# A change to a kernel

A Trainium2 kernel in raw Bass. Each change is traced through the code before it is run; then its result is given, and at the end why.

## The inputs

From the reference program:

~~~python
kernel_name = 'mk_xattn_ffn_d2_seqx_r4_1d46a8'
~~~

The reference program's inputs, by name, type and shape:

~~~text
x: float32 [2, 1024, 256]
ctx_1024: float32 [2, 77, 256]
fside_1x1xSxS2_0: float32 [1, 1, 1024, 77]
mask_BxSxS2_if1: int32 [2, 1024, 77]
L0_xattn_Wq: float32 [256, 256]
L0_xattn_Wk: float32 [256, 256]
L0_xattn_Wv: float32 [256, 256]
L0_xattn_Wo: float32 [256, 256]
L0_ffn_router_w: float32 [32, 256]
L0_ffn_router_bias: float32 [32]
L0_ffn_gate_w: float32 [32, 128, 256]
L0_ffn_up_w: float32 [32, 128, 256]
L0_ffn_down_w: float32 [32, 256, 128]
L0_ffn_sgate_w: float32 [512, 256]
L0_ffn_sup_w: float32 [512, 256]
L0_ffn_sdown_w: float32 [256, 512]
L1_xattn_Wq: float32 [256, 256]
L1_xattn_bq: float32 [256]
L1_xattn_Wk: float32 [256, 256]
L1_xattn_bk: float32 [256]
L1_xattn_Wv: float32 [256, 256]
L1_xattn_bv: float32 [256]
L1_xattn_Wo: float32 [256, 256]
L1_xattn_bo: float32 [256]
L1_ffn_gate_w: float32 [8, 256]
L1_ffn_gate_b: float32 [8]
L1_ffn_expert_bias: float32 [8]
L1_ffn_w1: float32 [8, 256, 1024]
L1_ffn_b1: float32 [8, 1024]
L1_ffn_w2: float32 [8, 1024, 256]
L1_ffn_b2: float32 [8, 256]
~~~

## The kernel

This version passes the check below. Parts that the changes do not touch are left out, as marked.

~~~python
from contextlib import ExitStack
import concourse.bass as bass
import numpy as np
from concourse import mybir
F32 = mybir.dt.float32
BF16 = mybir.dt.bfloat16
I32 = mybir.dt.int32
U32 = mybir.dt.uint32
ALU = mybir.AluOpType
ACT = mybir.ActivationFunctionType
AX = mybir.AxisListType
P = 128
B, S, D = 2, 1024, 256
S2 = 77
N = B * S
NT = N // P
# ... lines 17 to 21 left out
H, DH = 16, 16
HG = 4
NG = H // HG
PC = (H * S2 + P - 1) // P
LASTROWS = H * S2 - (PC - 1) * P
VC = DH + 1
E0, TOPK, F0 = 32, 4, 128
FS = 512
# ... lines 30 to 34 left out
TILES0 = (N * TOPK - E0) // P + E0
# ... lines 36 to 41 left out
HEAD0 = [P * c // S2 for c in range(PC)]
# ... lines 43 to 48 stand in the diff
def need(eng, sem, n):
    if not isinstance(n, int) or n > 0:
# ... lines 51 to 53 left out
def turns(tiles, v, n=4):
    return (tiles - v + n - 1) // n
def build(nc, A):
    ctx = ExitStack()
    with ctx:
        def sb(name, shape, dt=F32):
            return ctx.enter_context(nc.sbuf_tensor(name, shape, dt))
        def sem(name):
            return ctx.enter_context(nc.semaphore(name))
        def cut(region, at, shape, dt=F32):
            n = int(np.prod(shape))
            words = n if dt in (F32, I32, U32) else (n + 1) // 2
            v = region[:, at:at + words]
            if dt != F32:
                v = v.bitcast(dt)
            if len(shape) > 1:
                names = "abcd"[:len(shape)]
                v = v.rearrange(f"p ({' '.join(names)}) -> p {' '.join(names)}",
                                **dict(zip(names, shape)))
            return v, at + words
        v_rows = [nc.dram_tensor(f"v_rows{l}", (B, H * S2, DH), F32).ap() for l in range(2)]
        xn_d = [nc.dram_tensor(f"normed{l}", (N, D), F32).ap() for l in range(2)]
# ... lines 76 to 78 left out
        R2 = sb("R2", [P, E1 * FC1 * D])
        X = sb("X", [P, NT * D])
        U = sb("U", [P, UW])
        gu_w, _ = cut(R1, 0, (KC, E0, 2 * F0))
# ... lines 83 to 87 left out
        sgu_w, o = cut(R2, o, (KC, 2 * FS))
        sdown_w, o = cut(R2, o, (FS // P, D))
# ... lines 90 to 92 left out
        kbd, vbd, bias = [None, None], [None, None], [None, None]
        kbd[0], o = cut(R2, o, (B * KC, HG, S2))
        vbd[0], o = cut(R2, o, (B * PC, 3 * VC))
        bias[0], o = cut(R2, o, (TB, S2))
        assert o <= E1 * FC1 * D
        w2_w, _ = cut(R2, 0, (E1, FC1, D))
        x, _ = cut(X, 0, (NT, D))
# ... lines 100 to 104 left out
        bias[1], o = cut(U, o, (NT, S2))
        temp_at = o
# ... lines 107 to 110 left out
        yg, _ = cut(R1, 2 * KC * F1, (NYG * TOPK, D))
# ... lines 112 to 138 left out
        b2_b, _ = cut(R1, 2 * KC * F1 + NYG * TOPK * D, (E1, D))
# ... lines 140 to 150 left out
        hs = [None, None]
        o = temp_at
        hs[0], o = cut(U, o, (FS,))
        hs[1], o = cut(U, o, (FS,))
        th, o = cut(U, o, (FS,))
        hsT, o = cut(U, o, (FS // P, P))
# ... lines 157 to 175 left out
        ident = sb("ident", [P, P])
        tri = sb("tri", [P, P], BF16)
        ones16 = sb("ones16", [P, P], BF16)
        iota = sb("iota", [P, P])
        iota_e = iota[:, 0:E0]
        iota16 = sb("iota16", [P, P], BF16)
# ... lines 182 to 194 left out
        xT = sb("xT", [P, KC, P])
        xrT = sb("xrT", [P, KC, P])
# ... lines 197 to 206 left out
        m8 = [sb(f"m8_{i}", [P, 8]) for i in range(2)]
# ... lines 208 to 216 stand in the diff
        for i in range(4):
# ... lines 218 to 224 left out
        tile_i, o = cut(R2, o, (NT * TOPK,), I32)
        row_i, o = cut(R2, o, (NT * TOPK,), I32)
# ... lines 227 to 236 stand in the diff
        er, o = cut(U, o, (NT,))
        rk = sb("rk", [P, NT * TOPK])[:, :]
# ... lines 239 to 242 left out
        idx_all = sb("idx_all", [P, PLAN0], I32)
# ... lines 244 to 249 left out
        plan_e = sb("plan_e", [1, PLAN0], I32)
        y0 += [xr[0][:, :], xr[1][:, :]]
# ... lines 252 to 258 stand in the diff
        phases = [0]
        def phase_barrier(eng, k):
            eng.drain().then_inc(phase_end, 1)
            eng.wait_ge(phase_end, 5 * k)
# ... lines 263 to 271 left out
        bias_in = [sem("bias0_in"), sem("bias1_in")]
# ... lines 273 to 288 left out
        AT, ATL = Sems("at"), [Sems(f"at{l}", gath=NYG) for l in range(2)]
        RT, RTL = Sems("rt", saved=2), [Sems("rt0"), Sems("rt1")]
        R0, R1S = RTL
        SH = Sems("sh", rows=4, gu_mm=2)
        EX = [Sems("ex0", gath=NXG, out=4), Sems("ex1", gath=4, gath3=2, out=4)]
        block = ctx.enter_context(nc.Block())
        place = [0]
# ... lines 296 to 307 left out
        def par(j, n=2):
            return (place[0] + j) % n
        def attention_steps(step, last=NT + 2):
# ... lines 311 to 325 stand in the diff
            steps(eng, step, -5, E1, PLAN1 - 8, TILES1 - 1, 4)
        def load_expert(eng, regs, i, v, ne):
            if isinstance(i, int) and i < E1 and ne == E1:
# ... lines 329 to 339 left out
        def on(t, j, tiles=NT):
            return not isinstance(t, int) or 0 <= t + j < tiles
# ... lines 342 to 358 left out
        def _(sp):
# ... lines 360 to 374 left out
            sp.dma_start(sdown_w, A["sdown"]).then_inc(shared_in, 16)
            for name in ("Wk", "Wv", "Wq", "Wo"):
                sp.dma_start(attn_w[1][name], A[f"L1_{name}"]).then_inc(attn_in[1], 16)
# ... lines 378 to 384 stand in the diff
                e = bass.ds(k * EP, EP)
                save_rows(sp, 0, 2 * k, 0)
                sp.dma_start(gu_w[:, :, e, :], A["gu"][:, :, e, :]).then_inc(experts0_in, 16)
# ... lines 388 to 399 left out
            sp.dma_start(down_w[:, E0 - EP:, :], A["down"][:, E0 - EP:, :]).then_inc(experts0_in, 16)
            sp.wait_ge(RT["xt_mm"], NT)
            for u in range(2):
# ... lines 403 to 411 stand in the diff
                sp.wait_ge(EX[0]["y"], i + 1)
                sp.dma_start(y_d[bass.ds(i * P, P), :], y0[par(0, 4)]).then_inc(EX[0]["out"][par(0, 4)], 16)
# ... lines 414 to 420 stand in the diff
                             x[:, bass.ds(t, 1), :].rearrange("p a n -> p (a n)")).then_inc(RTL[1]["x_saved"], 16)
# ... lines 422 to 427 stand in the diff
                            sp.wait_ge(AT[(None, "q_mm", "pv_mm", "ot_mm")[g]], NT + t + (None, 5, 3, 3)[g])
# ... lines 429 to 438 left out
            def first_weights(i):
                if on(i, 0, TILES1):
# ... lines 441 to 443 left out
                    need(sp, EX[1]["h_mm"], 2 * (i - 1))
# ... lines 445 to 451 stand in the diff
            tri_f = chosen[:, 0:2 * P // E0, :].rearrange("p t e -> p (t e)").bitcast(F32)
            pool.dma_start(tri_f, A["tri"]).then_inc(tri_in, 16)
            pool.wait_ge(tri_in, 16)
            nc.gpsimd.tensor_copy(tri[:, :], tri_f)
            def attention(l):
                T, TL = AT, ATL[l]
                def step(t):
# ... lines 459 to 493 left out
            pool.wait_ge(R0["idx_all"], 1)
            for i in range(TILES0):
# ... lines 496 to 502 stand in the diff
                pool.wait_ge(RT["saved"][u], 16 * NT)
            pool.wait_ge(R1S["x_saved"], 16 * NT)
            pool.wait_ge(R0["idx_all"], 2)
# ... lines 506 to 508 left out
            def rows(i):
# ... lines 510 to 518 left out
            for s in range(-4, TILES1):
# ... lines 520 to 523 left out
                if on(s, 0, TILES1):
# ... lines 525 to 531 stand in the diff
            act.wait_ge(kv_w_in, 32)
            act.dma_start(x[:, FIRST:, :], A["x"][:, FIRST:, :]).then_inc(x_rest_in, 16)
# ... lines 534 to 540 left out
            def attention(l):
# ... lines 542 to 557 left out
                def step(t):
# ... lines 559 to 562 left out
                    if on(t, 2):
# ... lines 564 to 569 stand in the diff
                        ins = exps(t, n, 0)
# ... lines 571 to 595 left out
                    if on(t, 0):
                        act.wait_ge(T["ot_mm"], n + 1)
                        act.activation(oT[:, :, :].rearrange("p c n -> p (c n)"), bank[7][:, 0:D],
                                       ACT.Copy).then_inc(T["ot"], 1)
# ... lines 600 to 608 stand in the diff
                T, n = AT, 2 * NT - 1
                act.wait_ge(T["pt_mm"], 3 * n + 2)
                act.activation(pT[:, 4:8, :].rearrange("p c n -> p (c n)"), bank[6][:, :], ACT.Copy).then_inc(T["pt"], 1)
# ... lines 612 to 615 left out
                act.activation(oT[:, :, :].rearrange("p c n -> p (c n)"), bank[7][:, 0:D], ACT.Copy).then_inc(T["ot"], 1)
                for m in (n, n + 1):
# ... lines 618 to 638 stand in the diff
                if on(s, 3, TILES0):
                    act.wait_ge(X0["xt_mm"], s + 4)
# ... lines 641 to 645 left out
                if on(s, 2, TILES0):
                    act.wait_ge(X0["h_mm"], s + 3)
                    need(act, X0["h"], s + 1)
                    act.activation(th0[u], bank[2 + u][:, 0:F0], ACT.Silu).then_inc(X0["th"], 1)
# ... lines 650 to 656 stand in the diff
            act.activation(list1, bank[0][:, 0:P], ACT.Copy).then_inc(R1S["listed"], 1)
            X1 = EX[1]
            def experts1(s):
# ... lines 660 to 666 left out
                if on(s, 1, TILES1):
# ... lines 668 to 670 left out
                    for c in range(FC1 // 2):
                        ins = act.activation(hT1[v][:, c, :], bank[1 + 2 * v][:, c * P:(c + 1) * P], ACT.Relu,
# ... lines 673 to 679 stand in the diff
        def _(pe):
            def keep_busy(n, b=7):
                for _ in range(n):
                    pe.matmul(bank[b][:, :], ones16[:, :], ones16[:, 0:1].to_broadcast([P, 512]), start=True, stop=True)
# ... lines 684 to 686 left out
            def kv_v_mm(l):
                K, W = KV, attn_w[l]
                if l == 0:
                    pe.wait_ge(kv_w_in, 32)
                else:
                    pe.wait_ge(attn_in[1], 16 * 6)
                for b in range(B):
                    for c in range(KC):
                        mm = pe.matmul(kv_v[l][b], ctxT[:, c, b * S2:(b + 1) * S2], W["Wv"][:, c, :],
                                       start=(c == 0), stop=(c == KC - 1))
                    mm.then_inc(K["v_mm"], 1)
            def kv_k_mm(l):
                K, W = KV, attn_w[l]
                if l == 1:
                    pe.wait_ge(K["v_sb"], 2 * B)
                for m in range(KC):
                    for c in range(KC):
                        mm = pe.matmul(kv_k[l][m], W["Wk"][:, c, m * P:(m + 1) * P], ctxT[:, c, :],
                                       start=(c == 0), stop=(c == KC - 1))
                    mm.then_inc(K["k_mm"], 1)
# ... lines 707 to 709 left out
            def attention(l):
# ... lines 711 to 748 left out
                def weigh(t, n):
# ... lines 750 to 752 left out
                    for c in range(PC):
                        if c in (0, 4, 8):
                            pe.wait_ge(T["pt"], 3 * n + c // 4 + 1)
                        rows = P if c < PC - 1 else LASTROWS
# ... lines 757 to 782 left out
                def step0(t):
# ... lines 784 to 804 left out
                    if on(t, 2):
                        if t == -2:
                            pe.wait_ge(KV["v_sb"], B)
                            pe.wait_ge(KV["k_bd"], B * KC)
# ... lines 809 to 815 stand in the diff
# ... lines 816 to 821 left out
# ... lines 822 to 828 stand in the diff
                    n, u = t + NT, par(0)
                    TL = ATL[1]
# ... lines 831 to 833 left out
                    if on(t, 2):
# ... lines 835 to 840 stand in the diff
                        pe.wait_ge(T["ot"], n)
                    if on(t, -3):
                        pe.wait_ge(TL["chosen"], t - 2)
# ... lines 844 to 866 left out
                    if on(t, -1):
                        pe.wait_ge(RT["xn"], n)
                        if on(t, 2):
# ... lines 870 to 877 stand in the diff
                def turned(c, dst):
                    rows = min(P, H * S2 - c * P)
                    return pe.transpose(dst[0:rows, :], sc[u][:, c * P:c * P + rows], ident[:, :])
                def pv(c):
                    rows = P if c < PC - 1 else LASTROWS
# ... lines 883 to 963 left out
            def ranks():
                dst = bank[7][:, :].rearrange("p (t e) -> p t e", t=NT)
                pe.wait_ge(RT["planned"], 1)
                pe.matmul(dst, tri[:, :], chosen[:, :, :], start=True, stop=True, skip_group_check=True)
                for t in range(NT - 1):
                    mm = pe.matmul(dst[:, t + 1:, :], ones16[:, :],
                                   chosen[:, t:t + 1, :].to_broadcast([P, NT - 1 - t, E0]),
# ... lines 971 to 977 stand in the diff
                                   stop=(t == NT - 1))
# ... lines 979 to 985 stand in the diff
# ... lines 986 to 1003 left out
            def pick_rows1():
# ... lines 1005 to 1067 stand in the diff
            pe_experts = [pe.alloc_register(f"pe_expert{i}") for i in range(8)]
            def experts0(s):
# ... lines 1070 to 1091 left out
                if on(s, 0, TILES0):
# ... lines 1093 to 1095 left out
                    pe.matmul(bank[6 + u][:, 0:D], hT0[u], down_w[:, bass.ds(e, 1), :].rearrange("p a n -> p (a n)"),
                              start=True, stop=True).then_inc(X0["dn_mm"], 1)
                if on(s, 5, PLAN0) and (s + 5) % 4 == 0 or s == -3:
# ... lines 1099 to 1113 stand in the diff
            X1 = EX[1]
            pe.wait_ge(w2_in, 16 * 4 * E1)
            def experts1(s):
# ... lines 1117 to 1137 left out
                if on(s, 0, TILES1):
# ... lines 1139 to 1142 left out
                    for c in range(FC1):
                        if c == 0:
                            pe.wait_ge(X1["h"], s + 1)
                        if c == FC1 // 2:
                            pe.wait_ge(X1["ht"], s + 1)
                        mm = pe.matmul(bank[6 + u][:, 0:D], hT1[u][:, c, :],
                                       w2_w[:, bass.ds(e, 1), c, :].rearrange("p a n -> p (a n)"),
# ... lines 1150 to 1156 stand in the diff
                return (t + j) % TB
# ... lines 1158 to 1170 left out
            def values_of_ctx1():
                K = KV
                dve.memset(vf, 0.0).then_inc(K["vf_zero"], 1)
                dve.wait_ge(attn_in[1], 16 * 6)
                dve.tensor_scalar(bq4[:, :], bqk[:, 0, :], DH ** -0.5, None, ALU.mult).then_inc(K["bq"], 1)
                for b in range(B):
                    dve.wait_ge(K["v_mm"], 2 * B)
                    dve.tensor_tensor(v_sb[0:S2, b, :], kv_v[1][b], bv_b[0:S2, :], ALU.add).then_inc(K["v_sb"], 1)
            def keys(l):
                K = KV
                dve.wait_ge(consts_in, 16 * CONSTS)
                for m in range(KC):
                    dve.wait_ge(K["k_mm"], 2 * KC if l else m + 1)
                    if m:
                        dve.wait_ge(K["k_bd"], B * (KC * l + m))
                    dve.tensor_scalar(k_sb, kv_k[l][m], bqk[:, 1, m:m + 1] if l else 0.0, None,
                                      ALU.add).then_inc(K["k_sb"], 1)
                    dve.wait_ge(K["k_sb"], KC * l + m + 1)
                    for b in range(B):
                        dve.tensor_tensor(kbd[l][:, b * KC + m],
                                          k_sb[:, b * S2:(b + 1) * S2].unsqueeze(1).to_broadcast([P, HG, S2]),
                                          mask_k[:, :].unsqueeze(2).to_broadcast([P, HG, S2]),
                                          ALU.mult).then_inc(K["k_bd"], 1)
            def values(l, lo, hi):
                K = KV
                dve.wait_ge(K["v_back"], 16 * 2 * B * (l + 1))
                for i in range(lo, hi):
                    c = i % PC
                    v4 = vbd[l][:, i, :].rearrange("p (j d) -> p j d", j=3)
                    dve.tensor_tensor(v4[:, :, 0:DH], vf[:, i:i + 1, :].to_broadcast([P, 3, DH]),
# ... lines 1201 to 1210 stand in the diff
                    dve.tensor_tensor(rb[1][:, 0, :], rb[1][:, 0, :], rb[1][:, 1, :], ALU.add).then_inc(
                        RTL[1]["bias"], 1)
                    dve.wait_ge(RTL[1]["bias"], 1)
# ... lines 1214 to 1236 left out
                def step(t):
                    n = t + NT * l
                    ne, nk = (E0, E1)[l], (TOPK, 1)[l]
                    w, m = par(-2), n - 1
                    if l == 0 and isinstance(t, int) and t == -2:
                        keys(0)
                        dve.wait_ge(bias_in[0], 32)
                        dve.wait_ge(route_in[0], 32)
                    if l == 0 and isinstance(t, int) and t == -1:
                        values(0, 0, PC)
                    if l == 0 and isinstance(t, int) and t == 1:
# ... lines 1248 to 1253 left out
                        dve.tensor_tensor(ohr1, bank[7][:, RK1:RK1 + E1], oh1[par(-3)], ALU.mult).then_inc(TL["ohr"], 1)
# ... lines 1255 to 1293 left out
                    if l == 1 and on(t, -3):
                        dve.wait_ge(TL["rank"], t - 2)
                        dve.scalar_tensor_tensor(out=slot[:, bass.ds(t - 3, 1)], in0=ef[:, bass.ds(t - 3, 1)],
                                                 scalar=float(N), in1=rk[:, 0:1], op0=ALU.mult,
                                                 op1=ALU.add).then_inc(TL["slot"], 1)
# ... lines 1299 to 1304 stand in the diff
                                          ALU.is_equal).then_inc(TL["chosen"], 1)
# ... lines 1306 to 1353 left out
                    elif l == 1 and on(t, 4):
# ... lines 1355 to 1363 stand in the diff
                T, TL, n = AT, ATL[1], 2 * NT - 1
# ... lines 1365 to 1369 left out
                    dve.tensor_tensor(ohr1, bank[b][:, RK:RK + E1], oh1[k % 2], ALU.mult).then_inc(TL["ohr"], 1)
# ... lines 1371 to 1385 left out
                    dve.tensor_copy(ef[:, k:k + 1], i8[k % 2][:, 0:1]).then_inc(RT["ef"], 1)
# ... lines 1387 to 1486 left out
                dve.tensor_tensor(first1, first1, own_e, ALU.mult).then_inc(plan, 1)
                dve.wait_ge(plan, 2)
# ... lines 1489 to 1508 stand in the diff
                dve.wait_ge(planned, m + 1)
# ... lines 1510 to 1517 left out
            def plan0():
                planned = RT["planned"]
                dve.wait_ge(RT["c_mm"], 1)
                tile_counts(E0, bank[7][:, 0:E0], 0)
                dve.tensor_tensor(later[:, :], part_id[:, :].to_broadcast([P, E0]), end[:, :],
                                  ALU.is_ge).then_inc(planned, 1)
                dve.wait_ge(planned, 5)
                dve.tensor_reduce(past, later[:, :], AX.X, ALU.add).then_inc(planned, 1)
                dve.tensor_tensor(first_tile[:, :], end[:, :], cntf[:, :], ALU.subtract).then_inc(R0["chain"], 1)
                dve.wait_ge(planned, 6)
# ... lines 1528 to 1553 stand in the diff
                dve.wait_ge(R0["split"], 2)
                need(dve, R0["placed_mm"], t - 3)
                for j in range(TOPK):
                    a = t * TOPK + j
                    dve.tensor_scalar(oh_row[t % 4][:, j, :], iota16[:, :], row_f[:, a:a + 1], None, ALU.is_equal)
                    dve.tensor_scalar(oh_tile[t % 4][:, j, 0, :], iota16[:, 0:PLAN0], tile_f[:, a:a + 1],
                                      part_id[:, 0:1], ALU.is_equal, ALU.mult)
                    ins = dve.tensor_scalar(oh_tile[t % 4][:, j, 1, :], iota16[:, 0:PLAN0], tile_f[:, a:a + 1],
                                            float(P * t), ALU.is_equal, ALU.mult)
                ins.then_inc(R0["one_hot"], 1)
# ... lines 1564 to 1570 stand in the diff
                split = R0["split"]
                dve.wait_ge(ATL[1]["slot"], hi)
                dve.tensor_scalar(hi_i[:, lo:hi], slot[:, lo:hi], P.bit_length() - 1, None,
# ... lines 1574 to 1604 left out
            def weights():
                w3 = wgt[:, :].rearrange("p (t j) -> p t j", t=NT)
                dve.wait_ge(RTL[0]["exp"], 1)
                dve.tensor_reduce(es, w3, AX.X, ALU.add).then_inc(RTL[0]["weighing"], 1)
                dve.wait_ge(RTL[0]["weighing"], 1)
# ... lines 1610 to 1649 stand in the diff
                if isinstance(s, int) and s == 0:
                    dve.wait_ge(bias_in[1], 16)
                    dve.tensor_scalar(bias[1], bias[1].bitcast(I32), 0.0, MASKED, ALU.is_equal,
# ... lines 1653 to 1655 left out
                if on(s, 2, TILES0):
                    dve.wait_ge(X0["th"], s + 3)
                    dve.tensor_tensor(h0[u], th0[u], bank[2 + u][:, F0:2 * F0], ALU.mult).then_inc(X0["h"], 1)
                if on(s, 0, TILES0):
                    dve.wait_ge(X0["dn_mm"], s + 1)
# ... lines 1661 to 1667 stand in the diff
            rows1()
            X1 = EX[1]
# ... lines 1670 to 1672 left out
            def experts1(s):
# ... lines 1674 to 1688 left out
                if on(s, 0, TILES1):
# ... lines 1690 to 1692 left out
                    dve.tensor_tensor(y1[u], bank[6 + u][:, 0:D], b2_b[:, bass.ds(e, 1), :].rearrange("p a n -> p (a n)"),
                                      ALU.add).then_inc(X1["y"], 1)
                    dve.wait_ge(X1["y"], s + 1)
# ... lines 1696 to 1702 stand in the diff
    return {
        "ident": np.eye(P, dtype=np.float32),
# ... lines 1705 to 1709 left out
        "iota": np.tile(np.arange(P, dtype=np.float32), (P, 1)),
# ... lines 1711 to 1752 left out
~~~

## The check

Each version is built for the chip and then run in the instruction-level simulator with its race detector on. The run must end, and the outputs must be finite and agree with the reference within bounds. A version can fail by a data race, a semaphore race, a deadlock, NaN or inf, wrong values, a read of memory that it has not written, or a refusal by the build. The simulator fills memory that was never written with NaN and refuses most reads of bytes that still belong to an earlier tile.

## Change 1, to the kernel above

~~~diff
--- before.py
+++ after.py
@@ -43,6 +43,7 @@
 UW = 11600
 NXG = 6
 NYG = 4
+ND = 12
 NOH = NT
 TEMP_END = 9276
 VF_BACK = 632
@@ -208,9 +209,8 @@
         i8 = [sb(f"i8_{i}", [P, 8], U32) for i in range(2)]
         ef = sb("ef", [P, NT * TOPK])
         at_r2 = E0 * D + KC * 2 * FS + FS // P * D
-        oh, o = cut(R2, at_r2, (NT * TOPK, E0), BF16)
-        ohr, o = cut(R2, o, (NT * TOPK, E0))
-        pair, _ = cut(R2, o - NT * TOPK * E0, (2, NT, E0))
+        oh, _ = cut(U, temp_at - NT * S2, (NT * TOPK, E0), BF16)
+        ohr, o = cut(R2, at_r2, (NT * TOPK, E0))
         place_of, o = cut(R2, o, (NT, E0))
         oh_row, oh_tile = [], []
         at = o - NT * E0 - NT * TOPK * E0
@@ -227,10 +227,21 @@
         tile_f, o = cut(R2, o, (NT * TOPK,))
         row_f, o = cut(R2, o, (NT * TOPK,))
         assert o <= E1 * FC1 * D
+        o = at_r2
+        hsd = [None, None]
+        hsd[0], o = cut(R2, o, (FS,))
+        hsd[1], o = cut(R2, o, (FS,))
+        thd, o = cut(R2, o, (FS,))
+        hsTd, o = cut(R2, o, (FS // P, P))
+        rows_d = []
+        for i in range(NT - ND):
+            v, o = cut(R2, o, (D,))
+            rows_d.append(v)
         last16 = UW - 2 * E1
         oh1 = [cut(U, last16 + i * E1 // 2, (E1,), BF16)[0] for i in range(2)]
         ohr1 = cut(U, last16 + E1, (E1,))[0]
         chosen = sb("chosen", [P, NT, E0], BF16)
+        pairs = sb("pairs", [P, 2, 2, E0], BF16)
         before1 = chosen[:, :, :].rearrange("p t e -> p (t e)")
         o = temp_at + 4 * FS
         es, o = cut(U, o, (NT,))
@@ -252,7 +263,7 @@
         xg1 += [xn[0][:, :], xn[1][:, :]]
         rows_in = [xn[0][:, :], xn[1][:, :], xr[0][:, :], xr[1][:, :]]
         bank = [ctx.enter_context(nc.psum_tensor(f"bank{i}", [P, 512], F32)) for i in range(8)]
-        rows_T = [(bank[6], bank[5])[t] if t < 2 else bank[4] for t in range(NT)]
+        rows_T = [(bank[6], bank[5])[t] if t < 2 else bank[4] if t < ND else bank[7] for t in range(NT)]
         kv_v = [[bank[2 + b][0:S2, 0:D] for b in range(B)], [bank[7][0:S2, b * D:(b + 1) * D] for b in range(B)]]
         kv_k = [[bank[m][:, 0:B * S2] for m in range(KC)], [bank[7][:, m * B * S2:(m + 1) * B * S2] for m in range(KC)]]
         phase_end = sem("phase_end")
@@ -311,15 +322,14 @@
             for t in range(-5, last + 1):
                 place[0] = t % 2
                 step(t)
+        LATE = {-5: (ND - 2, ND - 1, ND), -3: (ND + 1,), -2: (ND + 2,)}
         def rows_asked(t):
             if t < -5:
                 return 0
             ahead = TOPK * (t + 6) if t < -1 else TOPK * 4 + (TOPK + 1) * (t + 2)
             return min(NT * TOPK, ahead, TOPK * (t + NYG + 4))
-        def shared_steps(step, first, last):
-            for t in range(first, last + 1):
-                place[0] = t % 4
-                step(t)
+        def has(t, lo, hi):
+            return lo <= t < hi
         def experts0_steps(eng, step):
             steps(eng, step, -6, 4, PLAN0 - 8, TILES0 - 1, 4)
         def experts1_steps(eng, step):
@@ -378,7 +388,6 @@
             sp.dma_start(b1T[:, :, :], A["b1"]).then_inc(b12_in, 16)
             sp.dma_start(bqk[:, :, :], A["bqk"]).then_inc(attn_in[1], 16)
             sp.dma_start(bv_b[0:S2, :], A["bv"].partition_broadcast(S2)).then_inc(attn_in[1], 16)
-            sp.dma_start(bias[1].bitcast(I32), A["mask1"]).then_inc(bias_in[1], 16)
             sp.dma_start(rw[1][:, :, :], A["rw1"]).then_inc(route_in[1], 16)
             sp.dma_start(rb[1][:, :, :], A["rb1"].partition_broadcast(P)).then_inc(route_in[1], 16)
             with sp.Fori(0, NT // 2 - 1) as k:
@@ -403,9 +412,13 @@
                 sp.wait_ge(RT["saved"][u], 16 * NT // 2)
             shared_rows(2)
             shared_rows(3)
-            for t in range(4, NT):
+            for t in range(4, ND):
                 sp.wait_ge(SH["xt_mm"], t - 3)
                 shared_rows(t)
+            sp.wait_ge(R0["idx_all"], 1)
+            sp.dma_start(bias[1].bitcast(I32), A["mask1"]).then_inc(bias_in[1], 16)
+            for t in range(ND, NT):
+                sp.dma_start(rows_d[t - ND], xn_d[0][t * P:(t + 1) * P, :]).then_inc(SH["rows"][t % 4], 16)
             kv_values(sp, 1)
             sp.dma_start(bo_b, A["bo"].partition_broadcast(P)).then_inc(bo_in, 16)
             def store(i):
@@ -414,7 +427,6 @@
             steps(sp, store, 0, 0, PLAN0 - 4, TILES0 - 1, 4)
             for u in range(4):
                 sp.wait_ge(EX[0]["out"][u], 16 * turns(TILES0, u))
-            phase_barrier(sp, 1)
             def save_x3(t):
                 sp.wait_ge(AT["x"], NT + t + 1)
                 sp.dma_start(x3_d[bass.ds(t * P, P), :],
@@ -422,6 +434,8 @@
             for t in range(NT):
                 save_rows(sp, 1, t, t % 2)
                 save_x3(t)
+                if t == 2:
+                    sp.wait_ge(SH["x"], NT)
                 if t < E1 + 4:
                     for g in range(4):
                         if g:
@@ -445,7 +459,7 @@
                     sp.dma_start(w1_of[par(0)], A["w1"][:, :, bass.ds(e, 1), :].rearrange(
                         "p c a f -> p c (a f)")).then_inc(w1_in[par(0)], 16)
             steps(sp, first_weights, 2, E1 + 4, PLAN1 - 4, TILES1 - 1, 4)
-            phase_barrier(sp, 2)
+            phase_barrier(sp, 1)
         @block.gpsimd
         def _(pool):
             pool.memset(ones16[:, :], 1.0).then_inc(ones_set, 1)
@@ -496,7 +510,8 @@
                 need(pool, EX[0]["xt_mm"], i - NXG + 1)
                 pool.indirect_dma_start(xg0[i % NXG], None, xn_d[0], bass.IndirectOffsetOnAxis(idx_all[:, i:i + 1], 0)
                                         ).then_inc(EX[0]["gath"][i % NXG], 16)
-            phase_barrier(pool, 1)
+            for u in range(4):
+                pool.wait_ge(EX[0]["out"][u], 16 * turns(TILES0, u))
             attention(1)
             X1, last_row = EX[1], pool.snap(N - 1)
             for u in range(2):
@@ -525,7 +540,7 @@
                     results(s)
             for v in range(4):
                 pool.wait_ge(X1["out"][v], 16 * turns(TILES1, v))
-            phase_barrier(pool, 2)
+            phase_barrier(pool, 1)
         @block.scalar
         def _(act):
             act.dma_start(x[:, 0:FIRST, :], A["x"][:, 0:FIRST, :]).then_inc(x_in, 16)
@@ -564,6 +579,8 @@
                         act.wait_ge(T["xt_mm"], n + 3)
                         act.activation(xT[:, :, :].rearrange("p c n -> p (c n)"), bank[4][:, 0:D],
                                        ACT.Copy).then_inc(T["xt"], 1)
+                    if l == 1 and t == -2:
+                        shared(NT - 1, ND, NT)
                     if on(t, 0):
                         transposed(n, 1)
                     if l == 1 and on(t, 1):
@@ -600,9 +617,12 @@
                     if l == 1 and on(t, -1):
                         rows_to_route(n)
                 def step_and_shared(t):
-                    if l == 0 and isinstance(t, int) and t == NT:
-                        shared_steps(shared, -2, -1)
-                        place[0] = t % 2
+                    if l == 0 and t == NT:
+                        shared(-2, 0, ND)
+                        shared(-1, 0, ND)
+                    if l == 1 and t in LATE:
+                        for a in LATE[t]:
+                            shared(a, ND, NT)
                     step(t)
                 attention_steps(step_and_shared, (NT + 2, NT - 2)[l])
             def last_tile1():
@@ -618,21 +638,23 @@
                     act.wait_ge(RT["xt_mm"], m)
                     act.activation(xrT[:, :, :].rearrange("p c n -> p (c n)"), bank[4][:, 0:D],
                                    ACT.Copy).then_inc(RT["xt"], 1)
-            def shared(t):
-                if on(t, 1):
+            def shared(t, lo, hi):
+                th_, hsT_, xT_ = (th, hsT, xT) if lo == 0 else (thd, hsTd, xrT)
+                if has(t + 1, lo, hi):
                     act.wait_ge(SH["gu_mm"][0], t + 2)
                     need(act, SH["h"], t + 1)
-                    act.activation(th, bank[2 * par(1)][:, :], ACT.Silu).then_inc(SH["th"], 1)
-                if on(t, 0):
+                    act.activation(th_, bank[2 * ((t + 1) % 2)][:, :], ACT.Silu).then_inc(SH["th"], 1)
+                if has(t, lo, hi):
                     act.wait_ge(SH["ht_mm"], t + 1)
                     need(act, SH["dn_mm"], t)
-                    act.activation(hsT.rearrange("p c n -> p (c n)"), bank[5][:, :], ACT.Copy).then_inc(SH["ht"], 1)
-                if on(t, 2):
+                    act.activation(hsT_.rearrange("p c n -> p (c n)"), bank[5][:, :], ACT.Copy).then_inc(SH["ht"], 1)
+                if has(t + 2, lo, hi):
                     act.wait_ge(SH["xt_mm"], t + 3)
-                    act.activation(xT[:, :, :].rearrange("p c n -> p (c n)"), rows_T[t + 2][:, 0:D],
+                    act.activation(xT_[:, :, :].rearrange("p c n -> p (c n)"), rows_T[t + 2][:, 0:D],
                                    ACT.Copy).then_inc(SH["xt"], 1)
             attention(0)
-            shared_steps(shared, 0, NT - 1)
+            for t in range(ND):
+                shared(t, 0, ND)
             X0 = EX[0]
             def experts0(s):
                 u = par(0)
@@ -650,7 +672,6 @@
             experts0_steps(act, experts0)
             act.wait_ge(RT["below"], NT)
             act.activation(wgt[:, :], wgt[:, :], ACT.Exp).then_inc(R0["exp"], 1)
-            phase_barrier(act, 1)
             attention(1)
             last_tile1()
             act.wait_ge(R0["placed_mm"], 2 * NT)
@@ -673,7 +694,7 @@
                                              bias=b1_of[v][:, c:c + 1])
                     ins.then_inc(X1["h"], 1)
             experts1_steps(act, experts1)
-            phase_barrier(act, 2)
+            phase_barrier(act, 1)
         def batch(t, j):
             return (t + j) // TB
         @block.tensor
@@ -809,7 +830,7 @@
                         scores(t, n)
                     if on(t, -1):
                         if t == NT:
-                            shared(-1)
+                            shared(-1, 0, ND)
                         if t == NT - 1:
                             pe.wait_ge(T["copied"], 2 * NT)
                             keep_busy(4, 0)
@@ -822,7 +843,7 @@
                     if t == -1:
                         keep_busy(6)
                     if t == NT - 1:
-                        shared(-2)
+                        shared(-2, 0, ND)
                     if on(t, 0):
                         output_turned(n)
                 def step1(t):
@@ -835,6 +856,8 @@
                         if on(t, -2):
                             pe.wait_ge(RT["xt"], n - 1)
                         rows_turned(n, par(2))
+                    if t == -2:
+                        shared(NT - 1, ND, NT)
                     if on(t, 0):
                         transpose_p(n, u, 1)
                     if on(t, -1):
@@ -870,8 +893,13 @@
                             pe.wait_ge(T["q"], n + 3)
                         route_turned(par(-1))
                 step = (step0, step1)[l]
+                def step_and_shared(t):
+                    if l == 1 and t in LATE:
+                        for a in LATE[t]:
+                            shared(a, ND, NT)
+                    step(t)
                 pe.wait_ge(route_in[l], 32)
-                attention_steps(step, (NT + 2, NT - 2)[l])
+                attention_steps(step_and_shared, (NT + 2, NT - 2)[l])
             def last_tile1():
                 T, TL, W, n = AT, ATL[1], attn_w[1], 2 * NT - 1
                 u = (NT - 1) % 2
@@ -971,7 +999,7 @@
                                    start=False, stop=True, skip_group_check=True)
                 mm.then_inc(R0["rk_mm"], 1)
             def counts0():
-                pe.wait_ge(R0["chosen"], 1)
+                pe.wait_ge(R0["chosen"], NT)
                 pe.wait_ge(AT["x"], NT)
                 for t in range(NT):
                     mm = pe.matmul(bank[7][:, 0:E0], ones16[:, :], chosen[:, t, :], start=(t == 0),
@@ -979,7 +1007,7 @@
                 mm.then_inc(RT["c_mm"], 1)
             def plan_experts0():
                 pe.wait_ge(RT["planned"], 7)
-                pe.wait_ge(R0["chain"], 5)
+                pe.wait_ge(R0["chain"], 2)
                 pe.transpose(bank[7][0:1, 0:PLAN0], tile_e[0:PLAN0, :], ident[0:PLAN0, 0:PLAN0]).then_inc(
                     RT["turned"], 1)
             def rows_of_tiles(t):
@@ -1005,63 +1033,66 @@
                 pe.wait_ge(R1S["listed"], 1)
                 pe.wait_ge(R1S["pick"], 1)
                 pe.matmul(bank[7][:, P:P + PLAN1], list1, pick1, start=True, stop=True).then_inc(R1S["picked"], 1)
-            def shared(t):
+            def shared(t, lo, hi):
                 u = t % 2
                 v = 1 - u
+                late = lo == ND
+                xT_, hs_, hsT_ = (xrT, hsd, hsTd) if late else (xT, hs, hsT)
                 if t == -2:
                     pe.wait_ge(shared_in, 32)
                 def hidden(a):
                     for c in range(KC):
-                        mm = pe.matmul(bank[2 * v + a][:, :], xT[:, c, :], sgu_w[:, c, a * FS:(a + 1) * FS],
+                        mm = pe.matmul(bank[2 * v + a][:, :], xT_[:, c, :], sgu_w[:, c, a * FS:(a + 1) * FS],
                                        start=(c == 0), stop=(c == KC - 1))
                     mm.then_inc(SH["gu_mm"][a], 1)
-                if on(t, 1):
+                if has(t + 1, lo, hi):
                     pe.wait_ge(SH["xt"], t + 2)
                     need(pe, SH["h"], t)
                     hidden(0)
-                if t == 2:
-                    counts0()
-                if t == 3:
-                    ranks()
-                if t == 4:
-                    plan_experts0()
-                if t == NT - 2:
-                    pe.wait_ge(R0["idx_all"], 1)
-                    kv_v_mm(1)
-                if t == NT - 1:
-                    kv_k_mm(1)
-                if on(t, 0):
+                if not late:
+                    if t == 0:
+                        counts0()
+                    if t == 1:
+                        ranks()
+                    if t == 2:
+                        plan_experts0()
+                    if t == ND - 2:
+                        pe.wait_ge(R0["idx_all"], 1)
+                        kv_v_mm(1)
+                    if t == ND - 1:
+                        kv_k_mm(1)
+                if has(t, lo, hi):
                     pe.wait_ge(SH["h"], t + 1)
                     need(pe, SH["ht"], t)
                     for c in range(FS // P):
-                        mm = pe.transpose(bank[5][:, c * P:(c + 1) * P], hs[u][:, c * P:(c + 1) * P], ident[:, :])
+                        mm = pe.transpose(bank[5][:, c * P:(c + 1) * P], hs_[u][:, c * P:(c + 1) * P], ident[:, :])
                     mm.then_inc(SH["ht_mm"], 1)
-                if on(t, 1):
+                if has(t + 1, lo, hi):
                     hidden(1)
-                if t == 6:
+                if t == 3:
                     rows_of_tiles(0)
-                if 6 <= t < 14:
-                    for a in range(2 * t - 11, min(NT, 2 * t - 9)):
+                if 4 <= t < 9:
+                    for a in range(3 * t - 11, 3 * t - 8):
                         rows_of_tiles(a)
-                if on(t, 2):
+                if has(t + 2, lo, hi):
                     pe.wait_ge(SH["rows"][(t + 2) % 4], landed(t + 2, 4))
                     need(pe, SH["xt"], t + 2)
                     if t == 0:
                         pe.wait_ge(RT["lg"], NT)
+                    src = rows_d[t + 2 - ND] if late else rows_in[(t + 2) % 4]
                     for c in range(KC):
-                        mm = pe.transpose(rows_T[t + 2][:, c * P:(c + 1) * P],
-                                          rows_in[(t + 2) % 4][:, c * P:(c + 1) * P], ident[:, :])
+                        mm = pe.transpose(rows_T[t + 2][:, c * P:(c + 1) * P], src[:, c * P:(c + 1) * P], ident[:, :])
                     mm.then_inc(SH["xt_mm"], 1)
-                if on(t, 0):
+                if has(t, lo, hi):
                     pe.wait_ge(SH["ht"], t + 1)
                     need(pe, SH["x"], t)
                     for c in range(FS // P):
-                        mm = pe.matmul(bank[6][:, 0:D], hsT[:, c, :], sdown_w[:, c, :], start=(c == 0),
+                        mm = pe.matmul(bank[6][:, 0:D], hsT_[:, c, :], sdown_w[:, c, :], start=(c == 0),
                                        stop=(c == FS // P - 1))
                     mm.then_inc(SH["dn_mm"], 1)
             attention(0)
-            for t in range(NT - 1):
-                shared(t)
+            for t in range(ND - 1):
+                shared(t, 0, ND)
             X0 = EX[0]
             pe.wait_ge(experts0_in, 16 * NT)
             pe.wait_ge(R0["plan_e"], 1)
@@ -1099,15 +1130,13 @@
                     first = 0 if s == -3 else s + 5
                     pe.reg_load(pe_experts[first % 8:first % 8 + 4], plan_e[0:1, first:first + 4])
             experts0(-3)
-            shared(NT - 1)
+            shared(ND - 1, 0, ND)
             for s in range(-2, TILES0):
                 if s == 0:
-                    pe.wait_ge(SH["x"], NT)
+                    pe.wait_ge(SH["x"], ND)
                     pe.wait_ge(KV["k_sb"], 2 * KC)
                 experts0(s)
-            phase_barrier(pe, 1)
-            pe.wait_ge(ATL[1]["gath"][0], 16 * TOPK)
-            keep_busy(18)
+            pe.wait_ge(X0["y"], TILES0)
             attention(1)
             last_tile1()
             keep_busy(16, 6)
@@ -1150,7 +1179,7 @@
                                        start=(c == 0), stop=(c == FC1 - 1))
                     mm.then_inc(X1["dn_mm"], 1)
             experts1_steps(pe, experts1)
-            phase_barrier(pe, 2)
+            phase_barrier(pe, 1)
         @block.vector
         def _(dve):
             def tile_in_batch(t, j):
@@ -1201,10 +1230,22 @@
                                       mask_v[:, c, :].unsqueeze(2).to_broadcast([P, 3, DH]), ALU.mult)
                     dve.tensor_copy(v4[:, :, DH:DH + 1], mask_v[:, c, :].unsqueeze(2)).then_inc(K["v_bd"], 1)
             dve.memset(vf, 0.0).then_inc(KV["vf_zero"], 1)
+            oh4 = oh.rearrange("p (t j) e -> p t j e", t=NT)
+            def chosen0(k):
+                two = pairs[:, k % 2]
+                dve.wait_ge(RT["ef"], k + 1)
+                dve.tensor_tensor(oh4[:, k], iota_e.unsqueeze(1).to_broadcast([P, TOPK, E0]),
+                                  ef[:, k * TOPK:(k + 1) * TOPK].unsqueeze(2).to_broadcast([P, TOPK, E0]),
+                                  ALU.is_equal).then_inc(R0["choice"], 1)
+                dve.wait_ge(R0["choice"], 2 * k + 1)
+                dve.tensor_tensor(two, oh4[:, k, 0:2, :], oh4[:, k, 2:4, :], ALU.add).then_inc(R0["choice"], 1)
+                dve.wait_ge(R0["choice"], 2 * k + 2)
+                dve.tensor_tensor(chosen[:, k, :], two[:, 0], two[:, 1], ALU.add).then_inc(R0["chosen"], 1)
             def attention(l):
                 T, TL = AT, ATL[l]
                 if l == 0:
                     dve.wait_ge(x_in, 16)
+                    dve.tensor_copy(iota16[:, :], iota[:, :])
                 if l == 1:
                     dve.wait_ge(bias_in[1], 16)
                     dve.wait_ge(route_in[1], 32)
@@ -1299,6 +1340,8 @@
                     if on(t, -2):
                         dve.wait_ge(RT["ix"], m)
                         dve.tensor_copy(ef[:, bass.ds((t - 2) * nk, nk)], i8[w][:, 0:nk]).then_inc(RT["ef"], 1)
+                    if l == 0 and on(t, -3):
+                        chosen0(t - 3)
                     if l == 1 and on(t, -2):
                         dve.wait_ge(RT["ef"], m)
                         dve.tensor_tensor(oh1[w], iota_e[:, 0:E1], ef[:, bass.ds(t - 2, 1)].to_broadcast([P, E1]),
@@ -1355,9 +1398,13 @@
                         for j in range(2):
                             combine(t + 4, j)
                 def step_and_shared(t):
-                    if l == 0 and isinstance(t, int) and t == NT + 1:
-                        shared_steps(shared_step, -1, -1)
-                        place[0] = t % 2
+                    if l == 0 and t == NT + 1:
+                        shared_step(-1, 0, ND)
+                    if l == 1 and t in LATE:
+                        for a in LATE[t]:
+                            shared_step(a, ND, NT)
+                    if l == 1 and t == -1:
+                        shared_step(NT - 1, ND, NT)
                     step(t)
                 attention_steps(step_and_shared, (NT + 2, NT - 2)[l])
             def last_tile1():
@@ -1489,20 +1536,6 @@
                 dve.tensor_reduce(own_first1, first1, AX.X, ALU.add).then_inc(plan, 1)
                 dve.wait_ge(plan, 3)
                 dve.tensor_scalar(pick1, tile_less, own_first1, None, ALU.is_equal).then_inc(R1S["pick"], 1)
-            oh4 = oh.rearrange("p (t j) e -> p t j e", t=NT)
-            def choices():
-                k_all = NT * TOPK
-                dve.tensor_copy(iota16[:, :], iota[:, :])
-                dve.wait_ge(RT["ef"], NT)
-                dve.tensor_tensor(oh, iota_e.unsqueeze(1).to_broadcast([P, k_all, E0]),
-                                  ef[:, :].unsqueeze(2).to_broadcast([P, k_all, E0]),
-                                  ALU.is_equal).then_inc(R0["chain"], 1)
-                dve.wait_ge(R0["chain"], 1)
-                for a in range(2):
-                    dve.tensor_tensor(pair[:, a], oh4[:, :, 2 * a, :], oh4[:, :, 2 * a + 1, :],
-                                      ALU.add).then_inc(R0["chain"], 1)
-                dve.wait_ge(R0["chain"], 3)
-                dve.tensor_tensor(chosen[:, :, :], pair[:, 0], pair[:, 1], ALU.add).then_inc(R0["chosen"], 1)
             def tile_counts(ne, counted, m):
                 planned = RT["planned"]
                 dve.tensor_scalar(cnt[:, 0:ne], counted, float(P - 1), None, ALU.add).then_inc(planned, 1)
@@ -1528,26 +1561,26 @@
                 dve.tensor_scalar(tile_e[:, :], past, float(E0 - 1), None, ALU.min).then_inc(planned, 1)
             def places0():
                 dve.wait_ge(R0["rk_mm"], 1)
-                dve.wait_ge(R0["chain"], 4)
+                dve.wait_ge(R0["chain"], 1)
                 dve.scalar_tensor_tensor(out=place_of, in0=first_tile[:, :].unsqueeze(1).to_broadcast([P, NT, E0]),
                                          scalar=float(P), in1=bank[7][:, :].rearrange("p (t e) -> p t e", t=NT),
                                          op0=ALU.mult, op1=ALU.add).then_inc(R0["chain"], 1)
-                dve.wait_ge(R0["chain"], 5)
+                dve.wait_ge(R0["chain"], 2)
                 dve.tensor_tensor(ohr.rearrange("p (t j) e -> p t j e", t=NT),
                                   place_of.unsqueeze(2).to_broadcast([P, NT, TOPK, E0]), oh4,
                                   ALU.mult).then_inc(R0["chain"], 1)
             def slots0():
                 dve.wait_ge(RT["turned"], 1)
                 dve.tensor_copy(plan_e[:, 0:PLAN0], bank[7][0:1, 0:PLAN0]).then_inc(R0["plan_e"], 1)
-                dve.wait_ge(R0["chain"], 6)
+                dve.wait_ge(R0["chain"], 3)
                 dve.tensor_reduce(rk, ohr, AX.X, ALU.add).then_inc(R0["chain"], 1)
-                dve.wait_ge(R0["chain"], 7)
+                dve.wait_ge(R0["chain"], 4)
                 dve.tensor_copy(slot[:, :], rk).then_inc(R0["chain"], 1)
-                dve.wait_ge(R0["chain"], 8)
+                dve.wait_ge(R0["chain"], 5)
                 dve.tensor_scalar(tile_i, slot[:, :], P.bit_length() - 1, None,
                                   ALU.logical_shift_right).then_inc(R0["chain"], 1)
                 dve.tensor_scalar(row_i, slot[:, :], P - 1, None, ALU.bitwise_and).then_inc(R0["chain"], 1)
-                dve.wait_ge(R0["chain"], 10)
+                dve.wait_ge(R0["chain"], 7)
                 dve.tensor_copy(tile_f, tile_i).then_inc(R0["split"], 1)
                 dve.tensor_copy(row_f, row_i).then_inc(R0["split"], 1)
             def tiles_of(t):
@@ -1564,7 +1597,7 @@
             def rows0():
                 dve.wait_ge(R0["placed_mm"], NT)
                 dve.tensor_copy(idx_tens[:, :], bank[7][:, PLAN0:2 * PLAN0]).then_inc(R0["chain"], 1)
-                dve.wait_ge(R0["chain"], 11)
+                dve.wait_ge(R0["chain"], 8)
                 dve.tensor_tensor(idx_all[:, :], bank[7][:, 0:PLAN0], idx_tens[:, :], ALU.add).then_inc(
                     R0["idx_all"], 1)
             def split1(lo, hi, m):
@@ -1610,40 +1643,45 @@
                 dve.reciprocal(er, es).then_inc(RTL[0]["weighing"], 1)
                 dve.wait_ge(RTL[0]["weighing"], 2)
                 dve.tensor_tensor(w3, w3, er.unsqueeze(2).to_broadcast([P, NT, TOPK]), ALU.mult)
-            def shared(t):
-                if on(t, 0):
+            def shared(t, lo, hi):
+                if has(t, lo, hi):
                     dve.wait_ge(SH["dn_mm"], t + 1)
                     xt_ = x[:, bass.ds(t, 1), :].rearrange("p a n -> p (a n)")
                     dve.tensor_tensor(xt_, bank[6][:, 0:D], xt_, ALU.add).then_inc(SH["x"], 1)
-            def shared_hidden(t):
-                u = par(1)
-                if on(t, 1):
+            def shared_hidden(t, lo, hi):
+                u = (t + 1) % 2
+                hs_, th_ = (hsd, thd) if lo == ND else (hs, th)
+                if has(t + 1, lo, hi):
                     dve.wait_ge(SH["th"], t + 2)
                     dve.wait_ge(SH["gu_mm"][1], t + 2)
-                    dve.tensor_tensor(hs[u], th, bank[2 * u + 1][:, :], ALU.mult).then_inc(SH["h"], 1)
-            def shared_step(t):
-                shared_hidden(t)
-                if t == 2:
-                    plan0()
-                if t == 3:
-                    places0()
-                if t == 4:
-                    slots0()
-                if 5 <= t < 13:
-                    tiles_of(2 * t - 9)
-                if t == 13:
-                    rows0()
-                shared(t)
-                if t == 0:
-                    choices()
-                if 4 <= t < 12:
-                    tiles_of(2 * t - 8)
-                if t == NT - 2:
-                    values_of_ctx1()
-                if t == NT - 1:
-                    keys(1)
+                    dve.tensor_tensor(hs_[u], th_, bank[2 * u + 1][:, :], ALU.mult).then_inc(SH["h"], 1)
+            def shared_step(t, lo, hi):
+                shared_hidden(t, lo, hi)
+                if lo == 0:
+                    if t == 0:
+                        plan0()
+                    if t == 1:
+                        places0()
+                    if t == 2:
+                        slots0()
+                    if 3 <= t < 8:
+                        tiles_of(3 * t - 8)
+                    if t == 8:
+                        rows0()
+                shared(t, lo, hi)
+                if lo == 0:
+                    if t == 2:
+                        tiles_of(0)
+                    if 3 <= t < 8:
+                        tiles_of(3 * t - 7)
+                        tiles_of(3 * t - 6)
+                    if t == ND - 2:
+                        values_of_ctx1()
+                    if t == ND - 1:
+                        keys(1)
             attention(0)
-            shared_steps(shared_step, 0, NT - 1)
+            for t in range(ND):
+                shared_step(t, 0, ND)
             X0 = EX[0]
             def experts0(s):
                 u = par(0)
@@ -1661,7 +1699,6 @@
                     need(dve, X0["out"][par(0, 4)], 16 * (s // 4))
                     dve.tensor_copy(y0[par(0, 4)], bank[6 + u][:, 0:D]).then_inc(X0["y"], 1)
             experts0_steps(dve, experts0)
-            phase_barrier(dve, 1)
             weights()
             attention(1)
             last_tile1()
@@ -1696,7 +1733,7 @@
                     dve.wait_ge(X1["gath3"][u], landed(s, 2))
                     dve.tensor_tensor(y1[u], y1[u], x3g[u], ALU.add).then_inc(X1["y2"], 1)
             experts1_steps(dve, experts1)
-            phase_barrier(dve, 2)
+            phase_barrier(dve, 1)
 def constants():
     p = np.arange(P)
     f = P * np.arange(PC)[None, :] + p[:, None]
~~~

### Trace

**Step 1. Hunks in order.**
- Constant `ND = 12`.
- `oh` moves from R2 to U at `temp_at - NT * S2`, the bytes of `bias[1]`. `ohr` starts at `at_r2`; `pair` is gone.
- New R2 views `hsd`, `thd`, `hsTd`, `rows_d`; new SBUF `pairs`.
- `rows_T` uses bank 7 for tiles 12 to 15.
- `LATE` and `has` replace `shared_steps`.
- SP: the `mask1` load moves behind `idx_all`. Rows 4 to 11 keep the `xt_mm` wait; rows 12 to 15 go to `rows_d` after `idx_all`. Phase barrier 1 goes, and `wait_ge(SH["x"], NT)` is added at t == 2.
- Pool: barrier 1 becomes waits on `EX[0]["out"]`.
- ACT, PE, DVE: shared tiles 0 to 11 early, 12 to 15 inside attention(1); planning moves earlier; `chain` is renumbered; PE waits `X0["y"]`.
- DVE: `choices` becomes per-tile `chosen0` with semaphore `choice`.

**Step 2. Does `oh` fit and live safely over `bias[1]`?** NT*TOPK*E0 = 2048 bf16 = 1024 words, against 16*77 = 1232 words. The mask DMA now follows `sp.wait_ge(R0["idx_all"], 1)`. That increment follows chain 8, 7, 5, 4 and 3; chain 3 is the multiply in `places0`, the last printed reader of `oh`. The mask therefore lands after that read.

**Step 3. Chain counts.** `first_tile` gives 1, `place_of` 2, `ohr` 3, `rk` 4, `slot` 5, `tile_i` and `row_i` 7, `idx_tens` 8. The waits are 1, 2, 3, 4, 5, 7 and 8. In `plan_experts0` the wait for 2 means that bank 7's ranks have been read. All agree.

**Step 4. `chosen0`.** At step t it handles k = t-3, while `ef` for t-2 has just been issued. For k = 0 the `choice` waits are 1 and 2; for k = 15 they are 31 and 32. The last call comes at t = NT+2 = 18, so `chosen` reaches 16 inside attention(0). PE's `wait_ge(R0["chosen"], NT)` at t == 0 can be met. `pairs` alternates on k%2, and its readers and writers are all on DVE; before two[1] is rewritten, `choice` 2k+1 is waited. `iota16` is written much earlier than its readers.

**Step 5. Is `chosen` free at t = 3?** Pool stages `tri_f` in `chosen[:, 0:8]` and copies it to `tri` with no increment on the copy. DVE now writes `chosen` early. Whether DVE has already waited on a later Pool increment depends on lines 459 to 493, which are left out. Undecided.

**Step 6. One-hot schedule.** DVE makes tile 0 at t = 2, tiles 1 to 3 at t = 3, and 13 to 15 at t = 7. PE takes tile 0 at t = 3, 1 to 3 at t = 4, and 13 to 15 at t = 8. `tiles_of(4)` at t = 4 needs `placed_mm` 1, already given at PE t = 3. `tiles_of(7)` at t = 5 needs 4, given at PE t = 4. `tiles_of(13)` at t = 7 needs 10, given by PE t = 6 (tiles 7 to 9). No cycle appears.

**Step 7. R2 overlap.** From `at_r2`: `hsd` 0 to 1024, `thd` to 1536, `hsTd` to 2048, `rows_d` to 3072. `ohr` plus `place_of` span 2560 words, and `tile_f` and `row_f` are cut further on. The late row DMAs follow `idx_all`, which follows `wait_ge(R0["placed_mm"], NT)` and DVE's last `tiles_of`. The planning data are dead by then.

**Step 8. Row semaphores: can two loads be in flight on one?** All rows use `SH["rows"][t % 4]`. The old loop had `sp.wait_ge(SH["xt_mm"], t - 3)` before row t: row t-4, the previous user of that semaphore, had already been waited for and transposed. For rows 12 to 15 this wait is removed, and only `idx_all` >= 1 stands in its place. The old guards would be `xt_mm` >= 9, 10, 11 and 12.

What does `idx_all` guarantee? `rows0` runs at DVE t = 8 and waits `placed_mm` >= 16. PE's `shared(8)` order is: `hidden(0)`, transposes of the hidden rows, `hidden(1)`, `rows_of_tiles` 13, 14, 15, and only then `pe.wait_ge(SH["rows"][(t + 2) % 4], landed(t + 2, 4))` for row 10. At that point `xt_mm` is 10 (rows 0 to 9). DVE's `shared_hidden(8)` waits only for `gu_mm[1]` >= 10, also before the row-10 wait.

**Step 9. Values.** Row 12 on `rows[0]`: row 8 was consumed at PE t = 6, ordered. Row 13 on `rows[1]`: row 9 was consumed at t = 7, ordered. Row 14 on `rows[2]`: rows 2 and 6 gave 32, row 10 brings 48, row 14 brings 64. PE waits 48 for row 10, but nothing makes SP wait for row 10 to complete before issuing row 14. Row 15 against row 11 on `rows[3]` is the same at PE t = 9.

Could queue order help, since both are on SP? The Trainium skill's DMA page states that completion is not FIFO per issuing engine, and that two DMAs in flight on one semaphore can fill each other's count. So row 14's increments can satisfy the wait meant for row 10, and PE would read `rows_in[2]` unproven. `shared_rows` has omitted lines, but the late rows are plain `sp.dma_start` calls behind one wait, and the waits for rows 10 and 11 come later on PE. In the usual timing row 10, issued at `xt_mm` >= 7, has landed long before; the order is still not established.

**Step 10. Remaining places.** SP's `SH["x"] >= 16` at t == 2 is met by DVE's `shared_step(15)` at t = -1 of attention(1), before the tile-2 results SP already waits for; no cycle. Loads at t = 0 and 1 precede that wait, and their targets are in left-out lines. PE's `X0["y"]` wait covers reads of banks 6 and 7. The barrier is now k = 1 on all five engines, consistent. Late `hidden` for tile 15 writes banks 2 and 3 near layer 1's first scores, whose bank guards are left out.

**Step 11. Weighing.** The count arithmetic, overlays and planning schedule hold. The shared count on `rows[2]` and `rows[3]` is a structural hole in every schedule: the wait for 48 has two unordered candidate increments. It also arises in shared tiles 8 and 9, before attention(1). The `chosen` overlay is only a possible data race. The expected failure is a semaphore race.

Verdict before the run: it fails with a semaphore race (chance of passing: 14 in 100).

### Result

The version read memory that it had not written, or went out of bounds.

~~~text
RuntimeError: Attempt to read data for sbuf tensor iota (id: 13) accessed memory that's uninitialized
~~~

## Trying a fix

The message names SBUF tensor `iota` as read before it was written; id 13 is only its number. The change moved `dve.tensor_copy(iota16[:, :], iota[:, :])` from `choices` to the head of `attention(0)`. There DVE has waited only for `x_in`. Its printed wait `consts_in` for `16 * CONSTS`, which likely covers `iota`, stands in `keys(0)` at t == -2, while the steps start at -5. The copy must follow that wait. In `chosen0(0)`, first called at t == 3, it does, and the `choice` waits then stand between it and the one-hots. The same slip, a use moved out from under its guard, is step 9's: rows 14 and 15 lost `xt_mm` >= 11 and 12, so their increments are unordered with PE's waits for rows 10 and 11. The old wait returns there.

~~~diff
--- before.py
+++ after.py
@@ -419,4 +419,5 @@
             sp.dma_start(bias[1].bitcast(I32), A["mask1"]).then_inc(bias_in[1], 16)
             for t in range(ND, NT):
+                sp.wait_ge(SH["xt_mm"], t - 3)
                 sp.dma_start(rows_d[t - ND], xn_d[0][t * P:(t + 1) * P, :]).then_inc(SH["rows"][t % 4], 16)
             kv_values(sp, 1)
@@ -1235,4 +1236,6 @@
                 two = pairs[:, k % 2]
                 dve.wait_ge(RT["ef"], k + 1)
+                if k == 0:
+                    dve.tensor_copy(iota16[:, :], iota[:, :])
                 dve.tensor_tensor(oh4[:, k], iota_e.unsqueeze(1).to_broadcast([P, TOPK, E0]),
                                   ef[:, k * TOPK:(k + 1) * TOPK].unsqueeze(2).to_broadcast([P, TOPK, E0]),
@@ -1246,5 +1249,4 @@
                 if l == 0:
                     dve.wait_ge(x_in, 16)
-                    dve.tensor_copy(iota16[:, :], iota[:, :])
                 if l == 1:
                     dve.wait_ge(bias_in[1], 16)
~~~

The copy now follows the constants' wait and precedes the first `tiles_of(0)`. The restored waits end at `xt_mm` >= 12, which PE reaches in `shared(9)` using only rows up to 11, so SP cannot deadlock on them. No count or space changes. What remains open is the `chosen` overlay of step 5 and the bank and buffer guards of the late shared tiles in left-out lines; a fault there would have been hidden by this early stop. Chance of passing: 66 in 100.

The patched version passed the check.

The run confirms that both fixes together pass; it tests neither alone, and the patched version was not run on a chip. It cures the read and keeps the change. SP now holds rows 14 and 15, and `kv_values(sp, 1)` behind them, until PE has transposed rows 10 and 11. The waits for 9 and 10 add no order beyond `idx_all`. That `consts_in` covers `iota` rests on left-out lines. Step 5's `chosen` overlay stays unsettled there too.

## Why change 1 failed

The deciding rule is the Trainium skill's DMA rule that only the full completion count shows that the data has landed; the completion of a DMA on one queue does not vouch for a DMA on another queue. Before the change, DVE's program order protected the copy: `choices()` ran at t == 0 of the shared steps, behind `keys(0)`. On a chip the early copy could take stale bytes into `iota16`, never refreshed, and so spoil the one-hots that choose rows. Not run.

The trace in hindsight. Step 4 failed: "`iota16` is written much earlier than its readers". It checked the destination's readers and assumed that the source was ready. Step 1 also omits the added copy from its list. Step 8 says that `shared_hidden(8)` "waits only for `gu_mm[1]` >= 10", but it first waits for `SH["th"]` at 10 too; that count also comes before PE's wait for row 10, so the step's conclusion stands. Asking which wait covers `iota` would have exposed the fault.

Steps 8 and 9 found a separate fault, and the counts recheck: rows 2, 6 and 10 make 48 on `rows[2]`, and row 14 could be issued before row 10 was consumed. The patched version orders it by `sp.wait_ge(SH["xt_mm"], t - 3)`. The failing run stopped on the `iota` read, so no run shows the checker reporting this race alone.

Step 11 ranked that race first, although DVE reaches the `iota` copy at the start of `attention(0)`, far before shared tile 8.

To carry over. When a copy is hoisted to an earlier place on its engine, list the waits it used to stand behind and find the one that covers its source. A wait on the semaphore of a DMA on another queue does not by itself show that the source has landed.
